# A change to a kernel

A Trainium2 kernel in raw Bass. Each change is traced through the code before it is run; then its result is given, and at the end why.

## The inputs

From the reference program:

~~~python
kernel_name = 'mk_hybrid_d1_jaxref_r8_c68f3c'
~~~

The reference program's inputs, by name, type and shape:

~~~text
L0_attn_a_x: float32 [4, 512, 128]
L0_attn_a_norm_w: float32 [2, 128]
L0_attn_a_in_proj_w: float32 [2, 512, 128]
L0_attn_a_conv_w: float32 [2, 256, 4]
L0_attn_a_conv_b: float32 [2, 256]
L0_attn_a_x_proj_w: float32 [2, 40, 256]
L0_attn_a_dt_w: float32 [2, 256, 8]
L0_attn_a_dt_b: float32 [2, 256]
L0_attn_a_A_log: float32 [2, 256, 16]
L0_attn_a_Dp: float32 [2, 256]
L0_attn_a_out_w: float32 [2, 128, 256]
L0_attn_b_Wq: float32 [128, 64]
L0_attn_b_Wk: float32 [128, 64]
L0_attn_b_Wg1: float32 [128, 16]
L0_attn_b_Wg2: float32 [16, 64]
L0_attn_b_Wv: float32 [128, 128]
L0_attn_b_Wg: float32 [128, 128]
L0_attn_b_bg: float32 [128]
L0_attn_b_Wo: float32 [128, 128]
L0_ffn_gate_w: float32 [8, 128]
L0_ffn_w1: float32 [8, 128, 512]
L0_ffn_b1: float32 [8, 512]
L0_ffn_w2: float32 [8, 512, 128]
L0_ffn_b2: float32 [8, 128]
~~~

## The kernel

This version passes the check below. Parts that the changes do not touch are left out, as marked.

~~~python
from contextlib import ExitStack
import numpy as np
import concourse.bass as bass
from concourse import mybir
P = 128
D = 128
B, SEQ = 4, 512
TOK = B * SEQ
NCH = 4
CH = TOK // NCH
LAYERS = 2
HALVES = 2
NST = 16
DTR = 8
KCONV = 4
BETA = 0.6
QTOK = 1024
SPAN = 64
UNITS = TOK // SPAN
UPB = SEQ // SPAN
GRP = 4
EXP, DFF, CAP = 8, 512, 320
SLOTS = EXP * CAP
NBLK = TOK // P
ST = SLOTS // P
GS = 4
NT = 3
FJ = DFF // P
HEADS, DK, DV = 16, 4, 8
GT = HEADS * DK * DV // P
EPS = 1e-5
FAR = 4096.0
F32 = mybir.dt.float32
BF16 = mybir.dt.bfloat16
U32 = mybir.dt.uint32
ALU = mybir.AluOpType
ACT = mybir.ActivationFunctionType
AX = mybir.AxisListType
SM = {}
_at = 0
for _name, _n in (("conv_w", LAYERS * HALVES * KCONV), ("conv_b", LAYERS * HALVES), ("dt_b", LAYERS * HALVES),
                  ("dp", LAYERS * HALVES), ("norm_w", LAYERS), ("a_log", LAYERS * HALVES * NST),
                  ("b1", EXP * FJ), ("bg", 1), ("gate", EXP)):
    SM[_name] = _at
    _at += _n
SMALL = _at
C_ID, C_AVG, C_AVG8, C_TRI, C_ONE, C_RAMP, C_EBASE, C_MASK, C_IOTA, C_CENTRE = range(10)
NCONST = 10
XW = 3 * 2 * NST + DTR
GQ, GK, GV, GG, GO, GG1, GEND = 0, 512, 1024, 1536, 1664, 1792, 1808
NORMS = [(True, None), (False, 0), (False, 1), (True, None), (True, None)]
def pieces(e):
    a = e * CAP
    out = []
    while a < (e + 1) * CAP:
        n = min(P - a % P, (e + 1) * CAP - a)
        out.append((a // P, a % P, n, a - e * CAP))
        a += n
    return out
def centred_before(k):
    return sum(c for c, _ in NORMS[:k])
def build(nc, io):
    with ExitStack() as ctx:
        def sb(name, shape, dt=F32):
            return ctx.enter_context(nc.sbuf_tensor(name, shape, dt))
        sems = {}
        def sem(name):
            if name not in sems:
                sems[name] = ctx.enter_context(nc.semaphore(name))
            return sems[name]
        X = sb("X", [P, TOK])
        F = sb("F", [P, 8 * TOK])
        BIG = sb("BIG", [P, 12 * TOK])
        STK = sb("STK", [P, TOK], BF16)
        SEL = sb("SEL", [P, NST, P], BF16)
        AUX = sb("AUX", [P, TOK])
        WIN = sb("WIN", [P, LAYERS, 4 * P])
        XPW = sb("XPW", [P, LAYERS, HALVES, XW])
        DTW = sb("DTW", [P, LAYERS, HALVES * P])
        WOUT = sb("WOUT", [P, LAYERS, HALVES, P])
        SMT = sb("SMT", [P, SMALL])
        CST = sb("CST", [P, NCONST, P])
        NEGA = sb("NEGA", [P, LAYERS * HALVES, NST])
        RTS = sb("RTS", [P, 9, NBLK])
        IDX = sb("IDX", [P, ST], U32)
        A0 = sb("A0", [P, HALVES * NST * (UNITS + 1)])
        PS = ctx.enter_context(nc.psum_tensor("PS", [P, 8, CH], F32))
        ident = CST[:, C_ID, :]
        avg_all = CST[:, C_AVG, :]
        W1 = BIG[:, 0:2 * TOK].rearrange("p (e f) -> p e f", e=EXP)
        W2 = BIG[:, 2 * TOK:4 * TOK].rearrange("p (e j d) -> p e j d", e=EXP, j=FJ)
        RT = AUX[:, 0:10 * P].rearrange("p (i d) -> p i d", d=P)
        def tile(k):
            return BIG[:, (4 + k) * TOK:(5 + k) * TOK]
        XN = tile(7)
        def small(name, k=0):
            return SMT[:, SM[name] + k:SM[name] + k + 1]
        def ch(ap, c):
            return ap[:, c * CH:(c + 1) * CH]
        def flat(ap):
            return ap.rearrange("p a b -> p (a b)")
        xs = F[:, 0:2 * TOK].rearrange("p (m t) -> p m t", m=HALVES)
        zs = F[:, 2 * TOK:4 * TOK].rearrange("p (m t) -> p m t", m=HALVES)
        delta = F[:, 4 * TOK:6 * TOK].rearrange("p (m t) -> p m t", m=HALVES)
        u = F[:, 6 * TOK:8 * TOK].rearrange("p (m t) -> p m t", m=HALVES)
        Y = u
        def slot(par, k):
            return BIG[:, (9 * par + k) * 1024:(9 * par + k + 1) * 1024].rearrange("p (m t) -> p m t", m=HALVES)
        def xpad(par):
            return BIG[:, (9 * par + 7) * 1024:(9 * par + 7) * 1024 + HALVES * (SEQ + 3)].rearrange(
                "p (m t) -> p m t", m=HALVES)
        def split_rest(par):
            return slot(par, 6)[0:96, 0, :]
        def split_mid(par):
            return slot(par, 5)[0:96, 0, :].bitcast(BF16)[:, 0:CH]
        def b_rows(par):
            return slot(par, 5)[0:NST, 1, :]
        def rank(par):
            return slot(par, 6)[:, 1, :]
        dec = [BIG[:, g * 8192:(g + 1) * 8192].rearrange("p (m j n t) -> p m j n t", m=HALVES, j=GRP, n=NST) for g in (0, 1)]
        state = BIG[:, 16384:18432].rearrange("p (m n t) -> p m n t", m=HALVES, n=NST)
        prod = [BIG[:, 18432 + k * 2048:20480 + k * 2048].rearrange("p (m n t) -> p m n t", m=HALVES, n=NST) for k in (0, 1)]
        rbm = [BIG[0:SPAN + NST, 22528 + k * 1024:23552 + k * 1024] for k in (0, 1)]
        ut = [AUX[0:SPAN + NST, k * 256:(k + 1) * 256] for k in (0, 1)]
        us = [AUX[:, 512 + k * 128:640 + k * 128].rearrange("p (m t) -> p m t", m=HALVES) for k in (0, 1)]
        bt = AUX[0:SPAN, 768:768 + UNITS * NST].rearrange("p (i n) -> p i n", n=NST)
        carry = AUX[:, 1280:1312].rearrange("p (m n) -> p m n", m=HALVES)
        zero_w = AUX[0:SPAN + NST, 1312:1328]
        one_e = BIG[:, 9216:13312].rearrange("p (m t) -> p m t", m=HALVES)
        above = BIG[:, 18432:22528].rearrange("p (m t) -> p m t", m=HALVES)
        a0 = A0[:, :].rearrange("p (m n i) -> p m n i", m=HALVES, n=NST)
        rows_in = F[:, 0:SLOTS].rearrange("p (k d) -> p k d", d=P)
        rows_out = F[:, 3072:3072 + SLOTS].rearrange("p (k d) -> p k d", d=P)
        xdisp = F[:, 6144:6144 + SLOTS]
        hid = [F[:, 8704 + k * FJ * CAP:8704 + (k + 1) * FJ * CAP].rearrange("p (j s) -> p j s", j=FJ) for k in (0, 1)]
        xtok = F[:, 11264:11264 + TOK].rearrange("p (k d) -> p k d", d=P)
        fetched = F[:, 13312:13312 + TOK].rearrange("p (k d) -> p k d", d=P)
        diag = tile(3).rearrange("p (k d) -> p k d", d=P)
        row_hot = tile(0)[:, 0:TOK // 2].bitcast(BF16).rearrange("p (k d) -> p k d", d=P)
        passed = RT[:, 0:3, :].rearrange("p a b -> p (a b)")[:, 0:NBLK * (ST + 1)].rearrange("p (b h) -> p b h", h=ST + 1)
        tile_hot = RT[:, 3:6, :].rearrange("p a b -> p (a b)")[:, 0:NBLK * ST].bitcast(BF16).rearrange(
            "p (b i h) -> p b i h", i=2, h=ST)
        digits = CST[:, C_MASK, 64:64 + 2 * NBLK].rearrange("p (b i) -> p b i", i=2)
        centred = tile(4)
        sq_moe = tile(5)
        B2R = STK[:, :].bitcast(F32).rearrange("p (e d) -> p e d", e=EXP)
        GC = F[:, 8192:8192 + 2 * GT * P + HEADS * DK]
        GW = F[:, 9472:9472 + GEND]
        RED = GC[:, 0:GT * P].rearrange("p (g m) -> p g m", g=GT)
        SPR = GC[:, GT * P:2 * GT * P].rearrange("p (g m) -> p g m", g=GT)
        WG2 = GC[:, 2 * GT * P:2 * GT * P + HEADS * DK]
        token_dram = [nc.dram_tensor(f"tokens{k}", (TOK, D), F32, kind="Internal").ap() for k in (0, 1)]
        result_dram = [nc.dram_tensor(f"results{k}", (TOK, D), F32, kind="Internal").ap() for k in (0, 1)]
        def norm_input(k, c):
            if k == 0:
                return [(sem("x_loaded"), 16)]
            if k == 1:
                return [(sem("norm_out"), c + 1)]
            if k == 2:
                return [(sem("outproj_added"), c + 1)]
            if k == 3:
                return [(sem("moe_added"), c + 1)]
            return [(sem("o_copied"), c // 2 + 1)]
        def norm_buffers(k):
            src = tile(6) if k == 4 else X[:, :]
            dst = X[:, :] if k == 0 else (tile(6) if k == 4 else XN[:, :])
            t = {1: 4, 2: 0}.get(k, 3)
            return src, dst, tile(t), tile(t + 1), tile(t + 2)
        def norm_pe(pe, k):
            src, _, _, sq, _ = norm_buffers(k)
            avg = CST[:, C_AVG8, :] if k == 4 else avg_all
            if NORMS[k][0]:
                for c in range(NCH):
                    for s, v in norm_input(k, c):
                        pe.wait_ge(s, v)
                    pe.matmul(PS[:, c, :], avg, ch(src, c), start=True, stop=True).then_inc(sem("mean_ps"), 1)
            for c in range(NCH):
                pe.wait_ge(sem("squared"), NCH * k + c + 1)
                pe.matmul(PS[:, 4 + c, :], avg, ch(sq, c), start=True, stop=True).then_inc(sem("var_ps"), 1)
# ... lines 180 to 211 left out
        def rows_until(k, h):
            return NT * EXP * k + sum(1 for e in range(EXP) for tl, _, _, _ in pieces(e) if tl <= h)
        def norm_done(k, c=NCH - 1):
            return NCH * k + c + 1
        eps_tile = sb("EPSC", [P, 2])
        eps_col = eps_tile[:, 0:1]
        block = ctx.enter_context(nc.Block())
        @block.sync
        def _(sp):
            sp.dma_start(CST[:, :, :], io["consts"]).then_inc(sem("consts_loaded"), 16)
            sp.dma_start(X[:, :], io["x"]).then_inc(sem("x_loaded"), 16)
            sp.dma_start(SMT[:, :], io["small"]).then_inc(sem("small_loaded"), 16)
            sp.dma_start(WIN[:, :, :], io["w_in"]).then_inc(sem("mamba_loaded"), 16)
            sp.dma_start(XPW[:, :, :, :], io["w_x"]).then_inc(sem("mamba_loaded"), 16)
            sp.dma_start(DTW[96:96 + DTR + 1, :, :], io["w_dt"]).then_inc(sem("mamba_loaded"), 16)
            sp.dma_start(WOUT[:, :, :, :], io["w_out"]).then_inc(sem("mamba_loaded"), 16)
            sp.dma_start(F[0:96, 0:NST * P], io["sel"]).then_inc(sem("sel_loaded"), 16)
            sp.wait_ge(sem("zeros"), 1)
            for k in (0, 1):
                sp.dma_start(result_dram[k].rearrange("(p r) d -> p (r d)", p=P),
                             F[:, 6144:6144 + TOK]).then_inc(sem("results_zeroed"), 16)
            for L in range(LAYERS):
                sp.wait_ge(sem("z_ps"), HALVES * NCH * (L + 1))
                for k in (0, 1):
                    sp.dma_start(rbm[k][SPAN:SPAN + NST, :], io["momentum"]).then_inc(sem("momentum_rows"), 16)
            sp.wait_ge(sem("gated"), LAYERS * UNITS)
            sp.wait_ge(sem("state1"), LAYERS * UNITS)
            sp.dma_start(XN[:, :], io["x"]).then_inc(sem("x_again"), 16)
            sp.dma_start(W1[:, :, :], io["w1"]).then_inc(sem("experts_loaded"), 16)
            sp.dma_start(W2[:, :, :, :], io["w2"]).then_inc(sem("experts_loaded"), 16)
            sp.dma_start(flat(B2R), io["b2"]).then_inc(sem("b2_loaded"), 16)
            for k in (0, 1):
                for c in range(NCH):
                    sp.wait_ge(sem("token_rows"), NBLK * k + 4 * (c + 1))
                    sp.dma_start(token_dram[k][c * CH:(c + 1) * CH, :].rearrange("(j p) d -> p j d", p=P),
                                 xtok[:, 4 * c:4 * c + 4, :]).then_inc(sem("tokens_stored"), 16)
                sp.wait_ge(sem("scattered"), 16 * ST * (k + 1))
                for c in range(NCH):
                    sp.dma_start(fetched[:, 4 * c:4 * c + 4, :],
                                 result_dram[k][c * CH:(c + 1) * CH, :].rearrange("(j p) d -> p j d", p=P)
                                 ).then_inc(sem(f"fetched{c}"), 16)
                if k == 0:
                    sp.dma_start(GW, io["w_gla"]).then_inc(sem("gla_loaded"), 16)
                    sp.dma_start(GC, io["gla_consts"]).then_inc(sem("gla_loaded"), 16)
            for c in range(NCH):
                sp.wait_ge(sem("moe_added"), NCH + c + 1)
                sp.dma_start(io["out"][:, c * CH:(c + 1) * CH], ch(X[:, :], c)).then_inc(sem("out_stored"), 16)
            sp.wait_ge(sem("tokens_stored"), 16 * NCH * 2)
            sp.wait_ge(sem("results_zeroed"), 32)
            sp.wait_ge(sem("scattered"), 16 * ST * 2)
            sp.wait_ge(sem("out_stored"), 16 * NCH)
        @block.gpsimd
        def _(pool):
            nc.gpsimd.memset(eps_tile[:, :], EPS).then_inc(sem("eps_set"), 1)
            nc.gpsimd.memset(F[:, 6144:6144 + TOK], 0.0).then_inc(sem("zeros"), 1)
            pool.wait_ge(sem("sel_loaded"), 16)
            nc.gpsimd.tensor_copy(flat(SEL[0:96, :, :]), F[0:96, 0:NST * P]).then_inc(sem("sel_ready"), 1)
            for L in range(LAYERS):
                if L == 0:
                    pool.wait_ge(sem("norm_out"), norm_done(0))
                else:
                    pool.wait_ge(sem("state1"), L * UNITS)
                for par in (0, 1):
                    nc.gpsimd.memset(xpad(par)[:, :, 0:KCONV - 1], 0.0).then_inc(sem("pads_set"), 1)
                    pool.wait_ge(sem("pads_set"), 4 * L + 2 * par + 1)
                    nc.gpsimd.memset(rank(par)[96:P, :], 1.0).then_inc(sem("pads_set"), 1)
                    pool.wait_ge(sem("pads_set"), 4 * L + 2 * par + 2)
                if L == 0:
                    nc.gpsimd.memset(zero_w, 0.0).then_inc(sem("zero_set"), 1)
                def split(c):
                    q = NCH * L + c
                    pool.wait_ge(sem("split_rest"), q + 1)
                    rest, mid = split_rest(c % 2), split_mid(c % 2)
                    part = slice(c * CH, (c + 1) * CH)
                    nc.gpsimd.tensor_copy(mid, rest).then_inc(sem("split_mid"), 1)
                    pool.wait_ge(sem("split_mid"), q + 1)
                    nc.gpsimd.tensor_copy(STK[32:64, part], mid[32:64, :]).then_inc(sem("split_done"), 1)
                    pool.wait_ge(sem("split_done"), 2 * q + 1)
                    nc.gpsimd.tensor_tensor(STK[64:96, part], rest[64:96, :], mid[64:96, :], ALU.subtract).then_inc(sem("split_done"), 1)
                    pool.wait_ge(sem("split_done"), 2 * q + 2)
                def sp_rest(c):
                    part = slice(c * CH, (c + 1) * CH)
                    pool.wait_ge(sem("sp_low"), NCH * L + c + 1)
                    pool.wait_ge(sem("sp_max"), NCH * L + c + 1)
                    nc.gpsimd.tensor_tensor(above[:, :, part], above[:, :, part], delta[:, :, part], ALU.subtract).then_inc(sem("sp_rest"), 1)
                for c in range(NCH - 1):
                    split(c)
                for c in range(NCH - 1):
# ... lines 300 to 303 left out
                def inputs_of(s, base):
                    if not (isinstance(base, int) and base + s < 2):
                        pool.wait_ge(sem("ut_ps"), U0 + base + s - 1)
                    at = (base + s) * SPAN
                    sl = slice(at, at + SPAN) if isinstance(at, int) else bass.ds(at, SPAN)
                    nc.gpsimd.tensor_tensor(us[s % 2], delta[:, :, sl], xs[:, :, sl], ALU.mult).then_inc(sem("us_ready"), 1)
                def rows_of_b(s, base):
                    if not (isinstance(base, int) and base + s < 2):
                        pool.wait_ge(sem("v1_ps"), U0 + base + s - 1)
                        pool.wait_ge(sem("ut_ps"), U0 + base + s)
                    row = bt[:, base + s, :] if isinstance(base, int) else bt[:, bass.ds(base + s, 1), :].rearrange("p a n -> p (a n)")
                    nc.gpsimd.tensor_tensor(rbm[s % 2][0:SPAN, :].rearrange("p (n t) -> p n t", n=NST),
                                            CST[0:SPAN, C_MASK, 0:SPAN].unsqueeze(1).to_broadcast([SPAN, NST, SPAN]),
                                            row.unsqueeze(2).to_broadcast([SPAN, NST, SPAN]),
                                            ALU.mult).then_inc(sem("rb_ready"), 1)
                def fold(s, base):
                    p = prod[s % 2]
                    pool.wait_ge(sem("readout"), U0 + base + s + 1)
                    for h in (8, 4):
                        nc.gpsimd.tensor_tensor(p[:, :, 0:h, :], p[:, :, 0:h, :], p[:, :, h:2 * h, :], ALU.add
                                                ).then_inc(sem("folded"), 1)
                        if h == 8:
                            pool.wait_ge(sem("folded"), 2 * (U0 + base + s) + 1)
                def pool_slot(s, base, more=True):
                    if more:
                        inputs_of(s + 2, base)
                        rows_of_b(s + 2, base)
                    if not (isinstance(base, int) and base + s == 0):
                        fold(s - 1, base)
                pool.wait_ge(sem("bt_ready"), NCH * (L + 1))
                pool.wait_ge(sem("z_ps"), HALVES * NCH * (L + 1))
                pool.wait_ge(sem("delta_ready"), NCH * L + 1)
                for s in (0, 1):
                    inputs_of(s, 0)
                    rows_of_b(s, 0)
                pool.wait_ge(sem("delta_ready"), NCH * (L + 1))
                pool_slot(0, 0)
                pool_slot(1, 0)
                with pool.Fori(0, B - 1) as b:
                    for s in range(2, UPB + 2):
                        pool_slot(s, UPB * b)
# ... lines 345 to 347 left out
            for k in (0, 1):
                if k == 0:
                    pool.wait_ge(sem("gated"), LAYERS * UNITS)
                else:
                    pool.wait_ge(sem("attn_ps"), NCH)
                nc.gpsimd.memset(F[:, 0:SLOTS], 0.0).then_inc(sem("rows_zeroed"), 1)
                pool.wait_ge(sem("rows_zeroed"), k + 1)
                pool.wait_ge(sem("tokens_stored"), 16 * NCH * (k + 1))
                pool.wait_ge(sem("indices_ready"), k + 1)
                for h in range(ST):
                    nc.gpsimd.indirect_dma_start(
                        out=rows_in[:, h, :], out_offset=None,
                        in_=token_dram[k], in_offset=bass.IndirectOffsetOnAxis(ap=IDX[:, h:h + 1], axis=0),
                        bounds_check=TOK - 1, oob_is_err=False).then_inc(sem(f"gathered{h // GS}"), 16)
                pool.wait_ge(sem("results_zeroed"), 32)
                for h in range(ST):
                    pool.wait_ge(sem("rows_made"), rows_until(k, h))
                    nc.gpsimd.indirect_dma_start(
                        out=result_dram[k], out_offset=bass.IndirectOffsetOnAxis(ap=IDX[:, h:h + 1], axis=0),
                        in_=rows_out[:, h, :], in_offset=None, bounds_check=TOK - 1, oob_is_err=False
                    ).then_inc(sem("scattered"), 16)
        @block.scalar
        def _(act):
            chain = [0]
            def link(ins):
                chain[0] += 1
                ins.then_inc(sem("act_chain"), 1)
                act.wait_ge(sem("act_chain"), chain[0])
# ... lines 376 to 380 left out
            for L in range(LAYERS):
# ... lines 382 to 386 left out
                def inner_out(c):
                    q = NCH * L + c
                    for m in range(HALVES):
                        act.wait_ge(sem("inner_ps"), HALVES * q + m + 1)
                        if c >= 2:
                            act.wait_ge(sem("conv_done"), q - 1)
                        nc.scalar.activation(xpad(c % 2)[:, m, KCONV - 1:], PS[:, m, :], ACT.Copy).then_inc(sem("xb_out"), 1)
                def gate_out(c):
                    for m in range(HALVES):
                        act.wait_ge(sem("z_ps"), HALVES * (NCH * L + c) + m + 1)
                        nc.scalar.activation(ch(zs[:, m, :], c), PS[:, HALVES + m, :], ACT.Silu).then_inc(sem("z_out"), 1)
                def conv_out(c):
                    act.wait_ge(sem("conv_done"), NCH * L + c + 1)
                    nc.scalar.activation(xs[:, :, c * CH:(c + 1) * CH], slot(c % 2, 0), ACT.Silu).then_inc(sem("xs_ready"), 1)
                def small_out(c):
                    q = NCH * L + c
                    act.wait_ge(sem("xproj_ps"), q + 1)
                    nc.scalar.activation(rank(c % 2)[96:96 + DTR, :], PS[96:96 + DTR, 4, :], ACT.Copy).then_inc(sem("rank_ready"), 1)
                    nc.scalar.activation(b_rows(c % 2), PS[0:NST, 4, :], ACT.Copy).then_inc(sem("b_rows"), 1)
                def bt_out(c):
                    q = NCH * L + c
                    act.wait_ge(sem("bt_ps"), q + 1)
                    nc.scalar.activation(flat(bt[:, UPB * c:UPB * (c + 1), :]), PS[0:SPAN, 5, 0:UPB * NST], ACT.Copy
                                         ).then_inc(sem("bt_ready"), 1)
                def sp_abs(c):
                    act.wait_ge(sem("dt_ps"), NCH * L + c + 1)
                    nc.scalar.activation(delta[:, :, c * CH:(c + 1) * CH], PS[:, 6:8, :], ACT.Abs).then_inc(sem("sp_abs"), 1)
                def sp_max(c):
                    nc.scalar.activation(above[:, :, c * CH:(c + 1) * CH], PS[:, 6:8, :], ACT.Relu).then_inc(sem("sp_max"), 1)
                def sp_exp(c):
                    part = slice(c * CH, (c + 1) * CH)
                    act.wait_ge(sem("sp_abs"), NCH * L + c + 1)
                    nc.scalar.activation(delta[:, :, part], delta[:, :, part], ACT.Exp, scale=-1.0).then_inc(sem("sp_e"), 1)
                def skip_out(c):
                    act.wait_ge(sem("xs_ready"), NCH * L + c + 1)
                    for m in range(HALVES):
                        nc.scalar.activation(Y[:, m, c * CH:(c + 1) * CH], xs[:, m, c * CH:(c + 1) * CH], ACT.Copy,
                                             scale=small("dp", HALVES * L + m)).then_inc(sem("dx_ready"), 1)
                for c in range(NCH):
# ... lines 426 to 446 left out
                        sp_max(NCH - 1)
                act.wait_ge(sem("dec_zeroed"), 2 * L + 1)
                act.wait_ge(sem("delta_ready"), NCH * L + 1)
                U0 = L * UNITS
                def decays(gpar, part, tok0):
                    for j in range(8):
                        m, n = divmod(8 * part + j, NST)
                        sl = slice(tok0, tok0 + GRP * SPAN) if isinstance(tok0, int) else bass.ds(tok0, GRP * SPAN)
                        ins = nc.scalar.activation(
                            dec[gpar][:, m, :, n, 1:SPAN],
                            delta[:, m, sl].rearrange("p (j t) -> p j t", j=GRP)[:, :, 1:SPAN],
                            ACT.Exp, scale=NEGA[:, HALVES * L + m, n:n + 1])
                    if part == GRP - 1:
                        ins.then_inc(sem("decays_ready"), 1)
                def act_slot(s, base, group=True, turned=True):
                    if turned:
                        act.wait_ge(sem("ut_ps"), U0 + base + s + 3)
                        act.wait_ge(sem("v1_ps"), U0 + base + s + 1)
                        nc.scalar.activation(ut[s % 2], PS[0:SPAN + NST, 6, 0:256], ACT.Copy).then_inc(sem("ut_out"), 1)
                    if group:
                        g = s // GRP + 1
                        if s % GRP == 0 and not (isinstance(base, int) and base + s < GRP):
                            act.wait_ge(sem("state1"), U0 + base + s)
                        decays(g % 2, s % GRP, base * SPAN + g * GRP * SPAN)
                for part in range(GRP):
                    decays(0, part, 0)
                    if part == 0:
                        skip_out(NCH - 1)
                    if part < 2:
                        act.wait_ge(sem("ut_ps"), U0 + part + 1)
                        nc.scalar.activation(ut[part], PS[0:SPAN + NST, 6, 0:256], ACT.Copy).then_inc(sem("ut_out"), 1)
                    if part == 2:
                        act.wait_ge(sem("dec_zeroed"), 2 * L + 2)
                        act.wait_ge(sem("a0_arg"), L + 1)
                        nc.scalar.activation(a0[:, :, :, 0:UNITS], a0[:, :, :, 0:UNITS], ACT.Exp).then_inc(sem("a0_exp"), 1)
                act_slot(0, 0)
                act_slot(1, 0)
                with act.Fori(0, B - 1) as b:
                    for s in range(2, UPB + 2):
                        act_slot(s, UPB * b)
                for s in range(2, UPB):
                    act_slot(s, UNITS - UPB, s < GRP, s + 2 < UPB)
            def moe(k):
                for c in range(NCH):
                    act.wait_ge(sem("centred_ps"), NCH * k + c + 1)
                    nc.scalar.activation(ch(sq_moe, c), PS[:, c, :], ACT.Square).then_inc(sem("moe_squared"), 1)
                act.wait_ge(sem("token_var_ps"), k + 1)
                nc.scalar.activation(RTS[:, 8, :], PS[:, 1, 256:256 + NBLK], ACT.Sqrt, bias=eps_col).then_inc(sem("token_std"), 1)
                act.wait_ge(sem("token_rstd"), k + 1)
                for t in range(NBLK):
                    act.wait_ge(sem("rows_ps"), NCH * k + t // 4 + 1)
                    nc.scalar.activation(xtok[:, t, :], PS[:, 4 + t // 4, t % 4 * P:(t % 4 + 1) * P], ACT.Copy,
                                         scale=RTS[:, 8, t:t + 1]).then_inc(sem("token_rows"), 1)
                act.wait_ge(sem("shifted"), k + 1)
                nc.scalar.activation(RT[:, 1, :], RT[:, 0, :], ACT.Exp).then_inc(sem("route_exp"), 1)
                for e in range(EXP):
                    for j in range(FJ):
                        act.wait_ge(sem("hid_ps"), FJ * (EXP * k + e) + j + 1)
                        if e >= 2 and j == 0:
                            act.wait_ge(sem("rows_made"), NT * (EXP * k + e - 1))
                        nc.scalar.activation(hid[e % 2][:, j, :], PS[:, 2 + j, 0:CAP], ACT.Relu,
                                             bias=small("b1", FJ * e + j)).then_inc(sem("hidden"), 1)
            moe(0)
            norm_act(act, 3)
            act.wait_ge(sem("gla_loaded"), 32)
            act.wait_ge(sem("rank16_ps"), 2)
            nc.scalar.activation(tile(5)[0:16, 0:QTOK], flat(PS[0:16, 0:2, :]), ACT.Copy).then_inc(sem("rank16"), 1)
            act.wait_ge(sem("kg_ps"), NCH)
            gates = tile(0)[:, 0:QTOK]
# ... lines 516 to 518 left out
            def copy_o(th):
                act.wait_ge(sem("o_part"), GT * (th + 1))
                nc.scalar.activation(tile(6)[:, th * QTOK:(th + 1) * QTOK], flat(PS[:, 6:8, :]), ACT.Copy
                                     ).then_inc(sem("o_copied"), 1)
            def copy_v(i):
                act.wait_ge(sem("v_ps"), i + 1)
                if i >= 2:
                    act.wait_ge(sem("kv_done"), i - 1)
                nc.scalar.activation(zs[:, 0, (i % 2) * QTOK:(i % 2 + 1) * QTOK], flat(PS[:, 2:4, :]), ACT.Copy
                                     ).then_inc(sem("v_out"), 1)
            copy_v(0)
# ... lines 530 to 544 left out
        def _(dve):
            chain = [0]
            def link(ins):
                chain[0] += 1
                ins.then_inc(sem("dve_chain"), 1)
                dve.wait_ge(sem("dve_chain"), chain[0])
# ... lines 551 to 554 left out
            for L in range(LAYERS):
                norm_dve(dve, 1 + L)
                def sp_low(c):
                    q = NCH * L + c
                    part = slice(c * CH, (c + 1) * CH)
                    dve.wait_ge(sem("sp_e"), q + 1)
                    nc.vector.tensor_scalar(one_e[:, :, part], delta[:, :, part], 1.0, None, ALU.add).then_inc(sem("sp_u"), 1)
                    dve.wait_ge(sem("sp_u"), q + 1)
                    nc.vector.scalar_tensor_tensor(out=delta[:, :, part], in0=one_e[:, :, part], scalar=-1.0, in1=delta[:, :, part],
                                                   op0=ALU.add, op1=ALU.subtract).then_inc(sem("sp_low"), 1)
                for c in range(NCH + 1):
                    if c == NCH:
                        dve.wait_ge(sem("split_done"), 2 * (NCH * L + NCH - 1))
                        dve.wait_ge(sem("xs_ready"), NCH * (L + 1))
                        dve.wait_ge(sem("dt_ps"), NCH * (L + 1) - 1)
                        nc.vector.memset(BIG[:, 0:8192].rearrange("p (s t) -> p s t", t=SPAN)[:, :, 0:1], 0.0).then_inc(sem("dec_zeroed"), 1)
                        nc.vector.memset(carry, 0.0).then_inc(sem("carried"), 1)
                        for done in range(NCH - 1):
# ... lines 573 to 603 left out
                        nc.vector.tensor_tensor(split_rest((c - 1) % 2), bc, STK[0:96, part], ALU.subtract).then_inc(sem("split_rest"), 1)
# ... lines 605 to 611 left out
                dve.wait_ge(sem("delta_ready"), NCH * (L + 1))
                nc.vector.memset(BIG[:, 8192:16384].rearrange("p (s t) -> p s t", t=SPAN)[:, :, 0:1], 0.0).then_inc(sem("dec_zeroed"), 1)
                for m in range(HALVES):
                    ins = nc.vector.tensor_tensor(
# ... lines 616 to 647 left out
                def gate(s, base):
                    dve.wait_ge(sem("y_ps"), U0 + base + s + 1)
                    at = (base + s) * SPAN
                    sl = slice(at, at + SPAN) if isinstance(at, int) else bass.ds(at, SPAN)
                    nc.vector.tensor_tensor(Y[:, :, sl], PS[:, 7, 0:2 * SPAN].rearrange("p (m t) -> p m t", m=HALVES), zs[:, :, sl],
                                            ALU.mult).then_inc(sem("gated"), 1)
# ... lines 654 to 660 left out
                def add_projected(c):
                    dve.wait_ge(sem("outproj_ps"), NCH * L + c + 1)
                    nc.vector.tensor_tensor(ch(X[:, :], c), ch(X[:, :], c), PS[:, c, :], ALU.add).then_inc(sem("outproj_added"), 1)
# ... lines 664 to 673 left out
            def by_block(ap):
                return ap.rearrange("p (b e) -> p b e", e=EXP)
            def over(ap):
                return ap.unsqueeze(2).to_broadcast([P, NBLK, EXP])
            def moe(k):
# ... lines 679 to 681 left out
                R = [RT[:, i, :] for i in range(10)]
                S = [RTS[:, i, :] for i in range(8)]
# ... lines 684 to 735 left out
                def turned(g):
                    dve.wait_ge(sem("disp_ps"), ST // GS * k + g + 1)
                    nc.vector.tensor_copy(xdisp[:, g * CH:(g + 1) * CH], PS[:, g % 2, :]).then_inc(sem("dispatched"), 1)
                turned(0)
                turned(1)
                for e in range(EXP):
                    made(k, e)
                    if e + 2 < ST // GS:
# ... lines 744 to 747 left out
            def made(k, e):
                if k == 0 and e == 0:
                    dve.wait_ge(sem("b2_loaded"), 16)
                dve.wait_ge(sem("rows2_ps"), EXP * k + e + 1)
                for i, (h, a, n, _) in enumerate(pieces(e)):
                    nc.vector.tensor_tensor(rows_out[a:a + n, h, :], PS[a:a + n, 6 + e % 2, i * P:(i + 1) * P],
                                            B2R[a:a + n, e, :], ALU.add).then_inc(sem("rows_made"), 1)
# ... lines 755 to 790 left out
        def _(pe):
            def mm(out, lhsT, rhs, start=True, stop=True):
                return nc.tensor.matmul(out, lhsT, rhs, start=start, stop=stop)
            pe.wait_ge(sem("consts_loaded"), 16)
            norm_pe(pe, 0)
            for L in range(LAYERS):
# ... lines 797 to 799 left out
                def in_proj(c, part):
                    q = NCH * L + c
                    pe.wait_ge(sem("norm_out"), norm_done(1 + L, c))
                    for m in range(HALVES):
                        if c > 0:
                            pe.wait_ge(sem("z_out" if part else "xb_out"), HALVES * (q - 1) + m + 1)
                        k = HALVES * part + m
                        mm(PS[:, k, :], WIN[:, L, k * P:(k + 1) * P], ch(XN, c)).then_inc(sem("z_ps" if part else "inner_ps"), 1)
                def x_proj(c):
                    q = NCH * L + c
                    part = slice(c * CH, (c + 1) * CH)
                    pe.wait_ge(sem("xs_ready"), q + 1)
                    if c:
                        pe.wait_ge(sem("rank_ready"), q)
                        pe.wait_ge(sem("split_rest"), q)
                        pe.wait_ge(sem("bt_ready"), q)
                    for m in range(HALVES):
                        ins = mm(PS[0:XW, 4, :], XPW[:, L, m, :], xs[:, m, part], m == 0, m == HALVES - 1)
                    ins.then_inc(sem("xproj_ps"), 1)
                def dt_proj(c):
                    q = NCH * L + c
                    pe.wait_ge(sem("rank_ready"), q + 1)
                    if c:
                        pe.wait_ge(sem("sp_abs"), q)
                        pe.wait_ge(sem("sp_max"), q)
                    for m in range(HALVES):
                        ins = mm(PS[:, 6 + m, :], DTW[96:96 + DTR + 1, L, m * P:(m + 1) * P], rank(c % 2)[96:96 + DTR + 1, :])
                    ins.then_inc(sem("dt_ps"), 1)
                    pe.wait_ge(sem("b_rows"), q + 1)
                    for k in range(UPB):
                        ins = nc.tensor.transpose(PS[0:SPAN, 5, k * NST:(k + 1) * NST], b_rows(c % 2)[:, k * SPAN:(k + 1) * SPAN],
                                                  ident[0:NST, 0:NST])
                    ins.then_inc(sem("bt_ps"), 1)
                in_proj(0, 0)
                in_proj(0, 1)
                for c in range(NCH):
                    if c + 1 < NCH:
                        in_proj(c + 1, 0)
                        in_proj(c + 1, 1)
                    x_proj(c)
                    dt_proj(c)
                pe.wait_ge(sem("split_done"), 2 * NCH * (L + 1))
                pe.wait_ge(sem("sel_ready"), 1)
                pe.wait_ge(sem("zero_set"), 1)
                pe.wait_ge(sem("sp_abs"), NCH * (L + 1))
                pe.wait_ge(sem("sp_max"), NCH * (L + 1))
                pe.wait_ge(sem("dx_ready"), HALVES * NCH * (L + 1))
                pe.wait_ge(sem("momentum_rows"), 32 * (L + 1))
                U0 = L * UNITS
                def turn(s, base):
                    par = s % 2
                    pe.wait_ge(sem("us_ready"), U0 + base + s + 1)
                    if not (isinstance(base, int) and base + s == 0):
                        pe.wait_ge(sem("ut_out"), U0 + base + s)
                    if s % UPB == 0:
                        mm(PS[SPAN:SPAN + NST, 6, 0:256], zero_w, flat(CST[0:SPAN + NST, 0:2, :]))
                    else:
                        pe.wait_ge(sem("rb_ready"), U0 + base + s)
                        mm(PS[SPAN:SPAN + NST, 6, 0:256], rbm[1 - par].rearrange("p (n t) -> p n t", n=NST)[:, :, SPAN - 1],
                           ut[1 - par])
                    for m in range(HALVES):
                        ins = nc.tensor.transpose(PS[0:SPAN, 6, m * P:(m + 1) * P], us[par][:, m, :], ident)
                    ins.then_inc(sem("ut_ps"), 1)
                def sum_y(s, base):
                    pe.wait_ge(sem("folded"), 2 * (U0 + base + s) + 2)
                    if not (isinstance(base, int) and base + s == 0):
                        pe.wait_ge(sem("gated"), U0 + base + s)
                    at = (base + s) * SPAN
                    sl = slice(at, at + SPAN) if isinstance(at, int) else bass.ds(at, SPAN)
                    mm(PS[:, 7, 0:2 * SPAN], ident, Y[:, :, sl], True, False)
                    for n in range(4):
                        ins = mm(PS[:, 7, 0:2 * SPAN], ident, prod[s % 2][:, :, n, :], False, n == 3)
                    ins.then_inc(sem("y_ps"), 1)
                def out_proj(c):
                    pe.wait_ge(sem("gated"), U0 + UPB * (c + 1))
                    for m in range(HALVES):
                        ins = mm(PS[:, c, :], WOUT[:, L, m, :], Y[:, m, c * CH:(c + 1) * CH], m == 0, m == HALVES - 1)
                    ins.then_inc(sem("outproj_ps"), 1)
                def pe_slot(s, base, turned=True):
                    par = s % 2
                    first = isinstance(base, int) and base + s == 0
                    pe.wait_ge(sem("ut_out"), U0 + base + s + 1)
                    pe.wait_ge(sem("rb_ready"), U0 + base + s + 1)
                    for m in range(HALVES):
                        if not first:
                            pe.wait_ge(sem(f"state{m}"), U0 + base + s)
                        for j in range(2):
                            nc.tensor.matmul(PS[:, 2 * m + j, :], ut[par][:, m * P:(m + 1) * P],
                                             rbm[par][:, j * CH:(j + 1) * CH], start=True, stop=False, skip_group_check=True)
                    pe.wait_ge(sem("carried"), U0 + L + base + s + 1)
                    for m in range(HALVES):
# ... lines 891 to 921 left out
            def moe(k):
# ... lines 923 to 929 left out
                for t in range(NBLK):
                    ins = mm(PS[:, 0, EXP * t:EXP * (t + 1)], centred[:, t * P:(t + 1) * P],
                             SMT[:, SM["gate"]:SM["gate"] + EXP])
                ins.then_inc(sem("logits_ps"), 1)
                for c in range(NCH):
# ... lines 935 to 950 left out
                def turn_rows(g):
                    pe.wait_ge(sem(f"gathered{g}"), 16 * GS * (k + 1))
                    if g >= 2:
                        pe.wait_ge(sem("dispatched"), ST // GS * k + g - 1)
                    for i in range(GS):
                        ins = nc.tensor.transpose(PS[:, g % 2, i * P:(i + 1) * P], rows_in[:, GS * g + i, :], ident)
                    ins.then_inc(sem("disp_ps"), 1)
                def first_layer(e):
                    pe.wait_ge(sem("dispatched"), ST // GS * k + ((e + 1) * CAP + CH - 1) // CH)
                    for j in range(FJ):
                        if e:
                            pe.wait_ge(sem("hidden"), FJ * (EXP * k + e - 1) + j + 1)
                        mm(PS[:, 2 + j, 0:CAP], W1[:, e, j * P:(j + 1) * P], xdisp[:, e * CAP:(e + 1) * CAP]
                           ).then_inc(sem("hid_ps"), 1)
                def second_layer(e):
                    pe.wait_ge(sem("hidden"), FJ * (EXP * k + e + 1))
                    if e >= 2:
                        pe.wait_ge(sem("rows_made"), NT * (EXP * k + e - 1))
                    for i, (_, a, n, s0) in enumerate(pieces(e)):
                        for j in range(FJ):
                            ins = mm(PS[a:a + n, 6 + e % 2, i * P:(i + 1) * P], hid[e % 2][:, j, s0:s0 + n], W2[:, e, j, :],
                                     j == 0, j == FJ - 1)
                    ins.then_inc(sem("rows2_ps"), 1)
                turn_rows(0)
                first_layer(0)
                turn_rows(1)
                for e in range(EXP):
                    if e + 1 < EXP:
                        first_layer(e + 1)
                    if e + 2 < ST // GS:
# ... lines 981 to 995 left out
            def gate(c):
                mm(PS[:, 6 + c % 2, :], GW[:, GG:GG + P], ch(XN[:, :], c)).then_inc(sem("gate_ps"), 1)
# ... lines 998 to 1003 left out
            def part(i, bank, w0):
                th, g = divmod(i, GT)
                for j in range(2):
                    a = th * QTOK + j * CH
                    ins = mm(PS[:, bank + j, :], GW[:, w0 + g * P:w0 + (g + 1) * P], XN[:, a:a + CH])
                return ins
            def values(i):
                if i:
                    pe.wait_ge(sem("v_out"), i)
                part(i, 2, GV).then_inc(sem("v_ps"), 1)
            def keys(i):
                if i:
                    pe.wait_ge(sem("qs_done"), i)
                part(i, 0, GK).then_inc(sem("k_ps"), 1)
            def decay(i):
                th, g = divmod(i, GT)
                if i:
                    pe.wait_ge(sem("gla_state"), i)
                for j in range(2):
                    ins = mm(PS[:, 4 + j, :], SPR[th * kr:(th + 1) * kr, g, :],
                             tile(0)[th * kr:(th + 1) * kr, j * CH:(j + 1) * CH])
                ins.then_inc(sem("decay_ps"), 1)
            def read_out(i):
                th, g = divmod(i, GT)
                pe.wait_ge(sem("qs_done"), i + 1)
                if i == GT:
                    pe.wait_ge(sem("o_copied"), 1)
                for j in range(2):
                    ins = nc.tensor.matmul(PS[:, 6 + j, :], RED[:, g, :],
                                           tile(2)[:, (i % 2) * QTOK + j * CH:(i % 2) * QTOK + (j + 1) * CH],
                                           start=g == 0, stop=g == GT - 1)
                ins.then_inc(sem("o_part"), 1)
# ... lines 1036 to 1043 left out
                pe.wait_ge(sem("kv_done"), i + 1)
                part(i, 0, GQ).then_inc(sem("q_ps"), 1)
                if i == 0:
                    pe.wait_ge(sem("gate_out"), 2)
                    gate(2)
                    gate(3)
                    pe.wait_ge(sem("gate_out"), NCH)
                else:
                    read_out(i - 1)
            read_out(2 * GT - 1)
            norm_pe(pe, 4)
            for c in range(NCH):
                pe.wait_ge(sem("o_gated"), c + 1)
                mm(PS[:, c, :], GW[:, GO:GO + P], ch(xs[:, 1, :], c)).then_inc(sem("attn_ps"), 1)
            moe(1)
_SHAPES = {
    "x": (P, TOK), "consts": (P, NCONST, P), "small": (P, SMALL), "w_in": (P, LAYERS, 4 * P),
    "w_x": (P, LAYERS, HALVES, XW), "w_dt": (DTR + 1, LAYERS, HALVES * P), "w_out": (P, LAYERS, HALVES, P),
    "sel": (96, NST * P), "momentum": (NST, NST * SPAN), "w1": (P, EXP, DFF), "w2": (P, EXP, FJ, P), "b2": (P, EXP * P),
    "w_gla": (P, GEND), "gla_consts": (P, 2 * GT * P + HEADS * DK),
}
def _constants():
    i = np.arange(P)
    c = np.zeros((P, NCONST, P), np.float32)
    c[:, C_ID] = np.eye(P)
    c[:, C_AVG] = 1.0 / D
    c[:, C_AVG8] = (i[:, None] // DV == i[None] // DV) / DV
    c[:, C_TRI] = i[:, None] <= i[None]
    c[:, C_ONE] = 1.0
    c[:, C_RAMP] = EXP - i % EXP
    lag = i[None, :SPAN] - i[:SPAN, None]
    c[:SPAN, C_MASK, :SPAN] = np.where(lag >= 0, BETA ** np.maximum(lag, 0).astype(np.float64), 0.0)
    momentum = np.eye(NST)[:, :, None] * BETA ** (1.0 + np.arange(SPAN))
    c[:, C_EBASE] = (i % EXP) * CAP - 1
    c[:, C_IOTA] = i[None]
    c[:, C_CENTRE] = np.eye(P) - 1.0 / D
    number = P * np.arange(NBLK)[None] + i[:, None] - FAR
    c[:, C_MASK, 64:64 + 2 * NBLK] = np.stack([number // 64, number % 64], 2).reshape(P, -1)
    k, r = np.arange(96), np.arange(NST)
    sel = np.repeat((k[:, None] % 32 == NST + r[None]).astype(np.float32)[:, :, None], P, 2).reshape(96, -1)
    g, row = np.arange(GT), np.arange(P)
    head = g[:, None] * (P // (DK * DV)) + row[None] // (DK * DV)
    dk, dv = row // DV % DK, row % DV
    red = (head[:, :, None] * DV + dv[None, :, None] == i).astype(np.float32)
    spr = (head[:, None, :] * DK + dk[None, None, :] == i[None, :, None] % (HEADS * DK)).astype(np.float32)
    return (c, sel, momentum.astype(np.float32).reshape(NST, -1), red.transpose(1, 0, 2).reshape(P, -1),
            spr.transpose(1, 0, 2).reshape(P, -1))
def kernel(**inputs):
    import concourse.bacc as bacc
    from concourse.bass_utils import run_bass_kernel_spmd
    a = {k: np.asarray(v) for k, v in inputs.items()}
    ma = {k[len("L0_attn_a_"):]: v for k, v in a.items() if k.startswith("L0_attn_a_")}
    at = {k[len("L0_attn_b_"):]: v for k, v in a.items() if k.startswith("L0_attn_b_")}
    ff = {k[len("L0_ffn_"):]: v for k, v in a.items() if k.startswith("L0_ffn_")}
    consts, sel, momentum, red, spr = _constants()
    def halves(v):
        v = v.reshape(LAYERS, HALVES, P, -1)
        return v.transpose(2, 0, 1, 3).reshape(P, -1)
    small = np.concatenate([
        halves(ma["conv_w"]), halves(ma["conv_b"]), halves(ma["dt_b"]), halves(ma["Dp"]), ma["norm_w"].T,
        halves(ma["A_log"]), ff["b1"].reshape(EXP, FJ, P).transpose(2, 0, 1).reshape(P, -1),
        at["bg"].reshape(P, 1), ff["gate_w"].T], 1)
    xp = ma["x_proj_w"]
    bc = xp[:, DTR:]
    xw = np.concatenate([bc, bc, bc, xp[:, :DTR]], 1)
    rep_k = np.repeat(np.arange(HEADS * DK), DV)
    rep_v = (np.arange(HEADS)[:, None, None] * DV + np.zeros((1, DK, 1), int) + np.arange(DV)).reshape(-1)
    wg2 = np.zeros((P, HEADS * DK), np.float32)
    wg2[0:16] = at["Wg2"]
    arrays = {
        "x": ma["x"].reshape(TOK, D).T,
        "consts": consts,
        "small": small,
        "w_in": ma["in_proj_w"].transpose(2, 0, 1),
        "w_x": xw.reshape(LAYERS, XW, HALVES, P).transpose(3, 0, 2, 1),
        "w_dt": np.concatenate([ma["dt_w"].transpose(2, 0, 1), ma["dt_b"][None]], 0),
        "w_out": ma["out_w"].reshape(LAYERS, P, HALVES, P).transpose(3, 0, 2, 1),
        "sel": sel,
        "momentum": momentum,
        "w1": ff["w1"].transpose(1, 0, 2),
        "w2": ff["w2"].reshape(EXP, FJ, P, D).transpose(2, 0, 1, 3),
        "b2": np.repeat(ff["b2"].reshape(1, -1), P, 0),
        "w_gla": np.concatenate([at["Wq"][:, rep_k], at["Wk"][:, rep_k], at["Wv"][:, rep_v], at["Wg"], at["Wo"], at["Wg1"]], 1),
        "gla_consts": np.concatenate([red, spr, wg2], 1),
    }
    nc = bacc.Bacc("TRN2", target_bir_lowering=False, num_devices=1)
    io, host = {}, {}
    for name, shape in _SHAPES.items():
        host[f"in_{name}"] = np.ascontiguousarray(arrays[name])
        assert host[f"in_{name}"].shape == shape, (name, host[f"in_{name}"].shape, shape)
        io[name] = nc.dram_tensor(f"in_{name}", shape, F32, kind="ExternalInput").ap()
    io["out"] = nc.dram_tensor("out_x", (P, TOK), F32, kind="ExternalOutput").ap()
    build(nc, io)
    r = run_bass_kernel_spmd(nc, [host], core_ids=[0])
    return np.ascontiguousarray(r.results[0]["out_x"].T).reshape(B, SEQ, D)
~~~

## The check

Each version is built for the chip and then run in the instruction-level simulator with its race detector on. The run must end, and the outputs must be finite and agree with the reference within bounds. A version can fail by a data race, a semaphore race, a deadlock, NaN or inf, wrong values, a read of memory that it has not written, or a refusal by the build. The simulator fills memory that was never written with NaN and refuses most reads of bytes that still belong to an earlier tile. The race detector takes semaphore waits and drains, with what follows from them, as order. Queue order serves between TensorE's matmuls and transposes, except in the row-tile case below; on another engine it does not order a compute instruction's write after an earlier compute instruction's read, whatever the distance. It also counts as data races, when nothing orders them, two engines on one PSUM bank and 32-partition quadrant, reads included; two matmuls from different row tiles of one tiling mode into one bank and quadrant; and two Pool instructions in which different Q7 cores both read or both write the same 16 partitions, the cores being counted from each operand's start partition. A wait on an engine's compute instruction covers its earlier compute instructions. Most reads of SBUF or PSUM bytes last written under another tensor's name are refused, padding included.

## Change 1, to the kernel above

~~~diff
--- before.py
+++ after.py
@@ -120,8 +120,8 @@
         dec = [BIG[:, g * 8192:(g + 1) * 8192].rearrange("p (m j n t) -> p m j n t", m=HALVES, j=GRP, n=NST) for g in (0, 1)]
         state = BIG[:, 16384:18432].rearrange("p (m n t) -> p m n t", m=HALVES, n=NST)
         prod = [BIG[:, 18432 + k * 2048:20480 + k * 2048].rearrange("p (m n t) -> p m n t", m=HALVES, n=NST) for k in (0, 1)]
-        rbm = [BIG[0:SPAN + NST, 22528 + k * 1024:23552 + k * 1024] for k in (0, 1)]
-        ut = [AUX[0:SPAN + NST, k * 256:(k + 1) * 256] for k in (0, 1)]
+        rbm = [BIG[:, 22528 + k * 1024:23552 + k * 1024] for k in (0, 1)]
+        ut = [AUX[:, k * 256:(k + 1) * 256] for k in (0, 1)]
         us = [AUX[:, 512 + k * 128:640 + k * 128].rearrange("p (m t) -> p m t", m=HALVES) for k in (0, 1)]
         bt = AUX[0:SPAN, 768:768 + UNITS * NST].rearrange("p (i n) -> p i n", n=NST)
         carry = AUX[:, 1280:1312].rearrange("p (m n) -> p m n", m=HALVES)
@@ -233,7 +233,7 @@
             for L in range(LAYERS):
                 sp.wait_ge(sem("z_ps"), HALVES * NCH * (L + 1))
                 for k in (0, 1):
-                    sp.dma_start(rbm[k][SPAN:SPAN + NST, :], io["momentum"]).then_inc(sem("momentum_rows"), 16)
+                    sp.dma_start(rbm[k][SPAN:P, :], io["momentum"]).then_inc(sem("momentum_rows"), 16)
             sp.wait_ge(sem("gated"), LAYERS * UNITS)
             sp.wait_ge(sem("state1"), LAYERS * UNITS)
             sp.dma_start(XN[:, :], io["x"]).then_inc(sem("x_again"), 16)
@@ -278,6 +278,9 @@
                     pool.wait_ge(sem("pads_set"), 4 * L + 2 * par + 2)
                 if L == 0:
                     nc.gpsimd.memset(zero_w, 0.0).then_inc(sem("zero_set"), 1)
+                    pool.wait_ge(sem("zero_set"), 1)
+                    nc.gpsimd.memset(AUX[SPAN:P, 0:512], 0.0).then_inc(sem("zero_set"), 1)
+                    pool.wait_ge(sem("zero_set"), 2)
                 def split(c):
                     q = NCH * L + c
                     pool.wait_ge(sem("split_rest"), q + 1)
@@ -462,19 +465,20 @@
                     if turned:
                         act.wait_ge(sem("ut_ps"), U0 + base + s + 3)
                         act.wait_ge(sem("v1_ps"), U0 + base + s + 1)
-                        nc.scalar.activation(ut[s % 2], PS[0:SPAN + NST, 6, 0:256], ACT.Copy).then_inc(sem("ut_out"), 1)
+                        nc.scalar.activation(ut[s % 2][0:SPAN + NST, :], PS[0:SPAN + NST, 6, 0:256], ACT.Copy).then_inc(sem("ut_out"), 1)
                     if group:
                         g = s // GRP + 1
                         if s % GRP == 0 and not (isinstance(base, int) and base + s < GRP):
                             act.wait_ge(sem("state1"), U0 + base + s)
                         decays(g % 2, s % GRP, base * SPAN + g * GRP * SPAN)
+                act.wait_ge(sem("zero_set"), 2)
                 for part in range(GRP):
                     decays(0, part, 0)
                     if part == 0:
                         skip_out(NCH - 1)
                     if part < 2:
                         act.wait_ge(sem("ut_ps"), U0 + part + 1)
-                        nc.scalar.activation(ut[part], PS[0:SPAN + NST, 6, 0:256], ACT.Copy).then_inc(sem("ut_out"), 1)
+                        nc.scalar.activation(ut[part][0:SPAN + NST, :], PS[0:SPAN + NST, 6, 0:256], ACT.Copy).then_inc(sem("ut_out"), 1)
                     if part == 2:
                         act.wait_ge(sem("dec_zeroed"), 2 * L + 2)
                         act.wait_ge(sem("a0_arg"), L + 1)
@@ -840,7 +844,7 @@
                     dt_proj(c)
                 pe.wait_ge(sem("split_done"), 2 * NCH * (L + 1))
                 pe.wait_ge(sem("sel_ready"), 1)
-                pe.wait_ge(sem("zero_set"), 1)
+                pe.wait_ge(sem("zero_set"), 2)
                 pe.wait_ge(sem("sp_abs"), NCH * (L + 1))
                 pe.wait_ge(sem("sp_max"), NCH * (L + 1))
                 pe.wait_ge(sem("dx_ready"), HALVES * NCH * (L + 1))
@@ -1059,7 +1063,7 @@
 _SHAPES = {
     "x": (P, TOK), "consts": (P, NCONST, P), "small": (P, SMALL), "w_in": (P, LAYERS, 4 * P),
     "w_x": (P, LAYERS, HALVES, XW), "w_dt": (DTR + 1, LAYERS, HALVES * P), "w_out": (P, LAYERS, HALVES, P),
-    "sel": (96, NST * P), "momentum": (NST, NST * SPAN), "w1": (P, EXP, DFF), "w2": (P, EXP, FJ, P), "b2": (P, EXP * P),
+    "sel": (96, NST * P), "momentum": (P - SPAN, NST * SPAN), "w1": (P, EXP, DFF), "w2": (P, EXP, FJ, P), "b2": (P, EXP * P),
     "w_gla": (P, GEND), "gla_consts": (P, 2 * GT * P + HEADS * DK),
 }
 def _constants():
@@ -1086,7 +1090,8 @@
     dk, dv = row // DV % DK, row % DV
     red = (head[:, :, None] * DV + dv[None, :, None] == i).astype(np.float32)
     spr = (head[:, None, :] * DK + dk[None, None, :] == i[None, :, None] % (HEADS * DK)).astype(np.float32)
-    return (c, sel, momentum.astype(np.float32).reshape(NST, -1), red.transpose(1, 0, 2).reshape(P, -1),
+    momentum = np.concatenate([momentum.reshape(NST, -1), np.zeros((P - SPAN - NST, NST * SPAN))])
+    return (c, sel, momentum.astype(np.float32), red.transpose(1, 0, 2).reshape(P, -1),
             spr.transpose(1, 0, 2).reshape(P, -1))
 def kernel(**inputs):
     import concourse.bacc as bacc
~~~

### Trace

1. The hunks, in order.
   - `rbm` widens from partitions 0:80 to 0:128 of BIG columns 22528:24576. `ut` widens likewise over AUX columns 0:512.
   - The momentum DMA now writes `rbm[k][SPAN:P, :]`, 64 rows instead of 16.
   - Pool gains a wait `zero_set` 1, a memset of `AUX[SPAN:P, 0:512]` that raises `zero_set` to 2, and a wait for 2.
   - Both ScalarE evacuations of bank 6 write `ut[..][0:SPAN + NST, :]`, and ScalarE gains a wait for `zero_set` 2.
   - PE's `zero_set` wait goes from 1 to 2.
   - The `momentum` shape becomes (64, 1024), and the host appends 48 zero rows.

2. Operand shapes. In `turn`, `rbm[1 - par].rearrange(...)[:, :, SPAN - 1]` is now [128, 16] against `ut[1 - par]`, [128, 256], so K = 128 on both sides. The output `PS[SPAN:SPAN + NST, 6, 0:256]` has 16 partitions from 64, matching M = 16. In `pe_slot`, `ut[par][:, m * P:(m + 1) * P]` is [128, 128] and `rbm[par][:, j * CH:(j + 1) * CH]` is [128, 512]. The output is one 512-column fp32 bank, so the bank limit holds. The `zero_w` matmul keeps 80 rows on both sides, with `CST[0:SPAN + NST, 0:2, :]`. None of the printed operands mixes 80 with 128.

3. Does a row tile change and create a conflict in bank 6? The `zero_w` matmul has K = 80, which spans three row quadrants from partition 0; the new one has K = 128 from partition 0; the transposes of `us` also have K = 128. All start at row 0, so these three do not meet in the bank as distinct row tiles. The transposes write partitions 0:64 and the momentum product writes 64:80, which are different quadrants, so a `first_mm` of one leaves the other's bits alone, as the Trainium skill's PSUM page defines the zero region.

4. Are rows 80:128 of `ut` written before PE reads them? `ut[0]` is columns 0:256 and `ut[1]` is 256:512. The memset covers partitions 64:128 of columns 0:512, which includes 80:128 of both. PE has `pe.wait_ge(sem("zero_set"), 2)` before any `turn` or `pe_slot` of layer 0. Uninitialised NaN times zero is therefore excluded on this side.

5. Rows 80:128 of `rbm`. Column 22528 is 11 × 2048, so `rbm` lies exactly on `XN = tile(7)`, which holds normalised activations in all 128 partitions. Stale values there would multiply the zero rows of `ut` in any case. The DMA now writes 64 × 1024 zeros and powers: rows 64:80 carry momentum, rows 80:128 carry zeros. PE waits `momentum_rows` at 32(L + 1): 32 for layer 0, 64 for layer 1, each the full sum of two DMAs per layer. No intermediate count is used.

6. Does the wider DMA overwrite XN while someone still needs rows 80:128? SP waits `z_ps` at 8(L + 1). The last such increment belongs to `in_proj(3, 1)`, the last reader of XN in that layer, and PE matmuls complete in order. DVE's XN writes precede it through `norm_out`. For layer 1, `norm_dve` rewrites all of XN only after `outproj_added` for its input, which follows PE's use of `rbm` and hence PE's wait on `momentum_rows`. The layer 1 DMA then waits `z_ps` 16. Later, the `x_again` DMA waits `gated` and `state1` at 64, as it already had to for rows 0:80.

7. The rest of BIG. `xpad(1)` starts at 16384 and ends near 17414; `slot(1, 6)` ends at 16384; `above` and `prod` end at 22528. Nothing printed other than XN shares 22528:24576 during the scan. Pool's `rows_of_b` writes partitions 0:64 only, disjoint from the DMA's 64:128.

8. The Pool neighbours. The preceding memset of `zero_w` covers partitions 0:80 counted from 0, so core 4 serves 64:80. The new memset starts at 64, so core 0 serves 64:80. Different cores write the same 16 partitions, and the Trainium skill's GPSIMD page warns that consecutive Pool instructions are no barrier between cores. `pool.wait_ge(sem("zero_set"), 1)` stands between them. The following wait for 2 separates the new memset from the `split` copies and subtract, which start at partitions 0, 32 or 64. The `rank` memset before is closed by its `pads_set` wait.

9. Could the memset destroy live AUX data? It runs only under `if L == 0`, after `norm_out` reaches 4. Columns 512 and up hold `us`, `bt`, `carry` and `zero_w`, all outside 0:512. RT occupies AUX columns 0:1280 but is used in `moe`, after both layers. ScalarE's writes to `ut` rows 64:80 overlap the memset; `act.wait_ge(sem("zero_set"), 2)` comes before the `part` loop that issues the first of them. The left-out lines of `norm_dve` and `dve_slot` cannot be checked for other AUX users.

10. Do the zero rows survive into layer 1? In the loop, slots 0 and 1 are evacuated by `part` 0 and 1; a middle slot s = 5 writes `ut[1][0:80, :]`; the last evacuation, for slot 31, also stays within 0:80. No printed write reaches `ut` rows 80:128 after the memset. For layer 1 the zeros remain, and `rbm` rows 80:128 are rewritten by the second DMA pair after XN covered them.

11. Semaphore and deadlock check. `zero_set` has two Pool increments, the second issued after a wait for the first, so a value names one state. Pool's path to them depends on `norm_out` 4 and `pads_set`, plus the earlier `sel_loaded`. None of these depends on ScalarE passing its new wait, which sits after the projection work of layer 0. In layer 1 the wait for 2 already holds.

12. RT's first DVE writes in `moe` cover partitions 80:128, now previously written by Pool and read by PE. Pool → PE through `zero_set`, then PE → DVE through `v1_ps`/`y_ps` and the out-projection gives the same order as rows 0:80.

13. Host data. `momentum` is (16, 16, 64); reshaped it is (16, 1024); the zeros are (128 − 64 − 16, 1024) = (48, 1024). The concatenation is (64, 1024), cast to float32, and equals the declared shape, so the assert holds. The DMA destination is also [64, 1024]. The added products are 0 × 0, so sums are unchanged.

14. Weighing. No printed line leaves a new byte unwritten, unordered or wrongly shaped. The riskiest new access is PE's read of `ut` rows 80:128, closed by `pe.wait_ge(sem("zero_set"), 2)`; next is the core mismatch on 64:80, closed by the wait for 1. Remaining doubt lies in left-out lines of `pe_slot` that might use `rbm` or `ut` with an 80-row partner. The forecast is a pass.

Verdict before the run: it passes the check (chance of passing: 91 in 100).

### Result

The version passed the check.

## Why change 1 passed

A near version failed with a data race:

~~~text
RaceCondition: Serialization hazard (Pool instruction with Q7 core 0 writing SBUF partitions 64-79 then Pool instruction with Q7 core 4 writing SBUF partitions 64-79): the earlier instruction is Pool instruction #13 and engine Pool is only synchronized with Pool instructions through #12 when the current instruction issues; two Q7 cores both reading, or both writing, the same 16 SBUF partitions at the same time can corrupt data and hang the Pool engine (seen on trn2 hardware). Make the Pool engine wait for the earlier instruction's completion before it issues the current one.
Earlier instruction:
[cut]
~~~

From that version to this one:

~~~diff
--- before.py
+++ after.py
@@ -281,4 +281,5 @@
                     pool.wait_ge(sem("zero_set"), 1)
                     nc.gpsimd.memset(AUX[SPAN:P, 0:512], 0.0).then_inc(sem("zero_set"), 1)
+                    pool.wait_ge(sem("zero_set"), 2)
                 def split(c):
                     q = NCH * L + c
~~~

The weakest place is the new Pool memset of `AUX[SPAN:P, 0:512]`. Its operand starts at partition 64, so core 0 writes partitions 64-79. The memset of `zero_w` before it starts at 0 and covers 80 partitions, so core 4 writes 64-79 there. `pool.wait_ge(sem("zero_set"), 1)` orders that pair.

On the other side the next Pool instruction is `tensor_copy(mid, rest)` in `split(0)`, over partitions 0:96, where core 4 again writes 64-79. `pool.wait_ge(sem("zero_set"), 2)` orders it. `split`'s own `pool.wait_ge(sem("split_rest"), q + 1)` names no increment made by the memset.

The near version differs only by that missing wait. Its message names a core 0 write, then a core 4 write, of 64-79, with Pool synchronized only through #12, just before the unawaited #13. Instruction #13 is likely the new memset and the later one likely the `mid` copy; the later instruction is cut.

The deciding rule, two cores writing the same 16 partitions without a wait, comes from the message.

The zeros hold too: PE waits `zero_set` 2, the momentum DMA brings 48 zero rows, and ScalarE writes only `[0:SPAN + NST, :]`.

On a chip. No chip run of this version is shown, and a pass in the simulator leaves that open.

The trace in hindsight. Step 8 decided it: it placed core 4 against core 0 on 64:80 and gave each neighbour of the memset its own wait, including "The following wait for 2 separates the new memset from the `split` copies". The near version's race supports the second half. The wait for 1 was not removed in any run shown. Step 10's "No printed write reaches `ut` rows 80:128 after the memset" is too wide: in `moe`, `nc.scalar.activation(RT[:, 1, :], RT[:, 0, :], ACT.Exp)` writes AUX columns 128:256 in all partitions, though only after both layers, so the zeros last as long as they are needed. Step 9's doubt over unseen AUX users and step 14's over an 80-row partner in `pe_slot` rested on left-out lines; the pass settles both for the simulator. Step 12 also leaned on left-out lines, for where `v1_ps` rises and for the first RT writes in `moe`.

To carry over. When a Pool memset with a new start partition is inserted, work out which core serves each 16 partitions in it and in every Pool instruction before or after it that no Pool wait or drain orders against it, not only the one on either side. Where different cores write the same group, look for a Pool wait on the earlier one or on a later Pool compute instruction, or a drain, before the later one issues, even if the buffers differ.
